# Splitting the first input load and the closing layer-norm group of a two-block graph-network kernel into smaller pieces across engines

A Trainium2 kernel in raw Bass, reviewed for correctness before it was run.

## The reference

~~~python
import numpy as np
import jax
import jax.numpy as jnp
def _softmax(x, axis=-1):
    return jax.nn.softmax(x, axis=axis)
def _gelu(x):
    return jax.nn.gelu(x, approximate=True)
def _silu(x):
    return jax.nn.silu(x)
def _sigmoid(x):
    return jax.nn.sigmoid(x)
def _layernorm(x, axis=-1, eps=1e-05):
    m = jnp.mean(x, axis=axis, keepdims=True)
    v = jnp.var(x, axis=axis, keepdims=True)
    return (x - m) / jnp.sqrt(v + eps)
def _scatter_add(tgt, idx, src, axis=0):
    return tgt.at[idx].add(src)
def _segment_sum(src, seg, n):
    return jax.ops.segment_sum(src, seg, n)
kernel_name = 'mk_adj_resnorm_d2_adj_r2_2b12ed'
def setup_inputs(seed: int=0):
    np.random.seed(seed)
    _w = jnp.asarray
    def _rec_inputs():
        import jax
        import jax.numpy as jnp
        _gk = jax.random.key(seed)
        x = -0.000929 + 1 * jax.random.normal(jax.random.fold_in(_gk, 1), (2048, 128), jnp.float32)
        _w = (1.0 + jnp.arange(2048, dtype=jnp.float32)) ** (-0.5)
        _w = _w / _w.mean()
        _pij = jnp.clip(0.000976562 * _w[:, None] * _w[None, :], 0.0, 1.0)
        _a = jax.random.uniform(jax.random.fold_in(_gk, 2), (2048, 2048)) < _pij
        _a = jnp.logical_or(_a, jnp.eye(2048, dtype=bool))
        _af = _a.astype(jnp.float32)
        _af = _af * jax.random.uniform(jax.random.fold_in(_gk, 3), (2048, 2048), jnp.float32, 0.05, 1)
        adj = _af
        return (x, adj)
    x, adj = _rec_inputs()
    def _L0_gnn_setup():
        import jax, jax.numpy as jnp
        import numpy as np
        N = 4096
        D = 128
        key = jax.random.key(seed)
        kx, ka, kw1, kw2 = jax.random.split(key, 4)
        x = jax.random.normal(kx, (N, D), dtype=jnp.float32)
        A = jax.random.uniform(ka, (N, N), dtype=jnp.float32)
        s = 0.05
        W1 = jax.random.normal(kw1, (D, D), dtype=jnp.float32) * s
        b1 = jnp.zeros((D,), dtype=jnp.float32)
        W2 = jax.random.normal(kw2, (D, D), dtype=jnp.float32) * s
        b2 = jnp.zeros((D,), dtype=jnp.float32)
        return {'x': x, 'A': A, 'W1': W1, 'b1': b1, 'W2': W2, 'b2': b2}
    _L0_gnn_all = _L0_gnn_setup()
    _L0_gnn_in = {k: v for k, v in _L0_gnn_all.items() if k in ('W1', 'b1', 'W2', 'b2')}
    del _L0_gnn_all
    def _L1_gnn_setup():
        import jax, jax.numpy as jnp
        import numpy as np
        N = 4096
        F_IN = 128
        FILTERS = 128
        EDGE_PROB = 0.004
        key = jax.random.key(seed)
        k_x, k_a, k_w1, k_w2, k_w3 = jax.random.split(key, 5)
        x = jax.random.normal(k_x, (N, F_IN), dtype=jnp.float32)
        A = (jax.random.uniform(k_a, (N, N)) < EDGE_PROB).astype(jnp.float32)
        scale = 1.0 / np.sqrt(F_IN)
        W1 = jax.random.normal(k_w1, (F_IN, FILTERS), dtype=jnp.float32) * scale
        W2 = jax.random.normal(k_w2, (F_IN, FILTERS), dtype=jnp.float32) * scale
        W3 = jax.random.normal(k_w3, (F_IN, FILTERS), dtype=jnp.float32) * scale
        return {'x': x, 'A': A, 'W1': W1, 'W2': W2, 'W3': W3}
    _L1_gnn_all = _L1_gnn_setup()
    _L1_gnn_in = {k: v for k, v in _L1_gnn_all.items() if k in ('W1', 'W2', 'W3')}
    del _L1_gnn_all
    return {'x': x, 'adj': adj, 'L0_gnn_W1': _L0_gnn_in['W1'], 'L0_gnn_b1': _L0_gnn_in['b1'], 'L0_gnn_W2': _L0_gnn_in['W2'], 'L0_gnn_b2': _L0_gnn_in['b2'], 'L1_gnn_W1': _L1_gnn_in['W1'], 'L1_gnn_W2': _L1_gnn_in['W2'], 'L1_gnn_W3': _L1_gnn_in['W3']}
def reference(x, adj, L0_gnn_W1, L0_gnn_b1, L0_gnn_W2, L0_gnn_b2, L1_gnn_W1, L1_gnn_W2, L1_gnn_W3):
    import jax
    import jax.numpy as jnp
    def _L0_gnn_ref(x, A, W1, b1, W2, b2):
        import jax, jax.numpy as jnp
        import numpy as np
        N = 4096
        D = 128
        h = jax.nn.relu(jnp.matmul(A, jnp.matmul(x, W1)) + b1)
        h = jax.nn.relu(jnp.matmul(A, jnp.matmul(h, W2)) + b2)
        return h
    def _L1_gnn_ref(x, A, W1, W2, W3):
        import jax, jax.numpy as jnp
        import numpy as np
        N = 4096
        F_IN = 128
        FILTERS = 128
        EDGE_PROB = 0.004
        A2 = A @ A
        A3 = A2 @ A
        f1 = A @ x @ W1
        f2 = A2 @ x @ W2
        f3 = A3 @ x @ W3
        return (f1 + f2 + f3) / 3.0
    x = _layernorm(x + _L0_gnn_ref(x, adj, L0_gnn_W1, L0_gnn_b1, L0_gnn_W2, L0_gnn_b2), axis=-1)
    x = _layernorm(x + _L1_gnn_ref(x, adj, L1_gnn_W1, L1_gnn_W2, L1_gnn_W3), axis=-1)
    return x
_drawn_inputs = setup_inputs
def setup_inputs(seed=0):
    import zlib
    import numpy as np
    out = dict(_drawn_inputs(seed))
    spreads = {'L0_gnn_b1': (0.0, 0.1), 'L0_gnn_b2': (0.0, 0.1)}
    factors = {}
    for name, (base, spread) in spreads.items():
        noise = np.random.default_rng([zlib.crc32(name.encode()), seed]).standard_normal(out[name].shape)
        drawn = base * np.exp(spread * noise) if base else spread * noise
        out[name] = jnp.asarray(drawn.astype(out[name].dtype))
    for name, factor in factors.items():
        out[name] = (out[name] * factor).astype(out[name].dtype)
    return out
~~~

## The kernel before

This version passed the check below.

~~~python
from contextlib import ExitStack
import concourse.bass as bass
from concourse import mybir
P = 128
N = 2048
D = 128
TILES = N // P
CHUNK = 512
CHUNKS = N // CHUNK
TPC = CHUNK // P
GROUPS = 4
STREAMED = TILES // GROUPS - 1
BLOCKS = GROUPS * STREAMED
RING = 4
HOPS = 5
NORMED = (1, 4)
HALVES = 2
EPS = 1e-5
WIDE = TILES
LIFTS = {2: 0, 3: 1}
X_GROUPS = ((0, 4), (4, 8), (8, 12), (12, 16))
X_SPLIT = (0, 0, 0, 3)
WARM = 12
IN_FLIGHT = 16
F32 = mybir.dt.float32
F32R = mybir.dt.float32r
ALU = mybir.AluOpType
ACT = mybir.ActivationFunctionType
W2, B1, B2 = 0, D, D + 1
V3 = B2 + 1
PARAMS = V3 + D
def streamed(k):
    return k % (STREAMED + 1) != STREAMED
ALL = range(TILES)
TURNS = {2: [(0, range(0, 8)), (1, range(0, 8)), (0, range(8, 12)), (1, range(8, 12)), (0, range(12, 16)),
             (1, range(12, 16)), (2, ALL), (3, ALL)]}
WIDE_AFTER = {(2, 0): 9, (2, 1): 11}
def tile_order(hop):
    return [(hop, c, k) for c, tiles in TURNS.get(hop, [(c, ALL) for c in range(CHUNKS)]) for k in tiles]
def first_of(hop, c):
    return next(k for _, chunk, k in tile_order(hop) if chunk == c)
def all_steps():
    order = [step for hop in range(HOPS) for step in tile_order(hop)]
    after = {order.index((hop, c, TILES - 1)) + WIDE_AFTER.get((hop, c), 5): (hop, c, WIDE)
             for hop in LIFTS for c in range(CHUNKS)}
    steps = []
    for at, step in enumerate(order):
        steps.append(step)
        if at in after:
            steps.append(after[at])
    return steps
STEPS = all_steps()
def end_of(hop, c):
    return STEPS.index((hop, c, TILES - 1)) + 1
def post_step(hop, c):
    return end_of(hop, c) + (8 if (hop, c) == (2, 1) else 4)
BEFORE = [0]
for _, _, _k in STEPS:
    BEFORE.append(BEFORE[-1] + streamed(_k))
ITEMS = BEFORE[-1]
CLOSE = {"stats": (1, 3), "moments": (2, 4), "shift": (4, 6), "apply": (5, 6, 7, 8), "high": 9, "low": 10}
WIDELY = {"stats": (2, 6), "moments": (4, 8), "shift": (6, 10), "apply": (7, 8, 11, 12), "high": 13, "low": 15}
OVERHANG = 12
LIFT_STEP = (1, 2, 0)
def evacuations(n):
    return [(hop, c) for hop in range(HOPS) for c in range(CHUNKS)
            if (hop, c) != (HOPS - 1, CHUNKS - 1) and BEFORE[end_of(hop, c)] + RING == n]
def norm_plan(hop, c):
    return CLOSE if hop == HOPS - 1 or c == CHUNKS - 1 else WIDELY
def norms(n, part, at=None):
    return [(hop, c) for later in range(OVERHANG + RING) for hop, c in posts(n, later) if hop in NORMED
            and later == (norm_plan(hop, c)[part] if at is None else norm_plan(hop, c)[part][at])]
def posts(n, later):
    return [(hop, c) for hop in range(HOPS) for c in range(CHUNKS)
            if (hop, c) != (HOPS - 1, CHUNKS - 1) and BEFORE[post_step(hop, c)] + RING + later == n]
def graph_layers(nc: bass.Bass, a_t, lead_in, x_rows, params, lifts, out_rows):
    with ExitStack() as ctx:
        place = [1152]
        def sb(name, shape, dt=F32):
            at = place[0]
            size = 4
            for n in shape[1:]:
                size *= n
            place[0] += (size + 31) // 32 * 32
            return nc.alloc_sbuf_tensor_at(name, shape, dt, offset=at)
        def psum(name, shape, dt=F32):
            return ctx.enter_context(nc.psum_tensor(name, shape, dt))
        def sem(name):
            return ctx.enter_context(nc.semaphore(name))
        adj = sb("adj", [P, CHUNKS, BLOCKS, CHUNK])
        lead_blocks = range(BLOCKS - 5, BLOCKS)
        lead = nc.alloc_sbuf_tensor_at("lead", [P, 1 + TILES, D], F32, offset=place[0] - len(lead_blocks) * CHUNK * 4)
        resident_high = sb("resident_high", [P, CHUNKS, GROUPS, CHUNK], F32R)
        resident_raw = nc.alloc_sbuf_tensor_at("resident_raw", [P, CHUNKS, GROUPS, CHUNK], F32, offset=place[0])
        resident_low = sb("resident_low", [P, CHUNKS, GROUPS, CHUNK], F32R)
        ring_high = sb("ring_high", [P, RING, CHUNK], F32R)
        ring_low = sb("ring_low", [P, RING, CHUNK], F32R)
        operand_high = sb("operand_high", [P, 2, TILES, D], F32R)
        operand_low = sb("operand_low", [P, 2, TILES, D], F32R)
        nodes = sb("nodes", [P, TILES, D])
        chunk_t = sb("chunk_t", [P, CHUNK])
        par = sb("par", [P, PARAMS])
        lift_high = sb("lift_high", [P, len(LIFTS), D], F32R)
        lift_raw = nc.alloc_sbuf_tensor_at("lift_raw", [P, len(LIFTS), D], F32, offset=place[0])
        lift_low = sb("lift_low", [P, len(LIFTS), D], F32R)
        ident = sb("ident", [P, P])
        stats = sb("stats", [P, TPC, 6])
        moments = sb("moments", [P, TPC, 2])
        variance = sb("variance", [P, TPC])
        exponent = sb("exponent", [P, TPC])
        rstd = sb("rstd", [P, TPC])
        shift = sb("shift", [P, TPC])
        filters = psum("filters", [P, CHUNKS, CHUNK])
        pair = psum("pair", [P, 2, CHUNK])
        turned = psum("turned", [P, TPC, D])
        weighted = psum("weighted", [P, TPC, D])
        adj_in = [[sem(f"adj_in{c}_{n}") for n in range(BLOCKS)] for c in range(CHUNKS)]
        resident_in = [[sem(f"resident_in{c}_{j}") for j in range(GROUPS)] for c in range(CHUNKS)]
        lead_sems = [sem(f"lead_in{g}") for g in range(len(X_GROUPS))]
        first_multiplied = sem("first_multiplied")
        x_in = sem("x_in")
        layer_0_in = sem("layer_0_in")
        lifts_in = sem("lifts_in")
        layer_1_in = sem("layer_1_in")
        warm_ready = sem("warm_ready")
        ident_zero = sem("ident_zero")
        ident_ready = sem("ident_ready")
        high_ready = sem("high_ready")
        low_ready = sem("low_ready")
        high_used = sem("high_used")
        low_used = sem("low_used")
        resident_high_ready = sem("resident_high_ready")
        resident_low_ready = sem("resident_low_ready")
        lift_high_ready = sem("lift_high_ready")
        lift_low_ready = sem("lift_low_ready")
        chunk_summed = sem("chunk_summed")
        chunk_evacuated = sem("chunk_evacuated")
        post_multiplied = sem("post_multiplied")
        operand_high_ready = sem("operand_high_ready")
        operand_low_ready = sem("operand_low_ready")
        residual_added = sem("residual_added")
        stats_ready = sem("stats_ready")
        moments_ready = sem("moments_ready")
        variance_ready = sem("variance_ready")
        exponent_ready = sem("exponent_ready")
        rstd_ready = sem("rstd_ready")
        shift_ready = sem("shift_ready")
        normalised = sem("normalised")
        last_normalised = sem("last_normalised")
        out_stored = sem("out_stored")
        block = ctx.enter_context(nc.Block())
        half_tiles = TPC // HALVES
        last_hop_groups = [slice(c * TPC, (c + 1) * TPC) for c in range(CHUNKS - 1)]
        last_hop_groups += [slice(t, t + half_tiles) for t in range(TILES - TPC, TILES, half_tiles)]
        last_banks = [weighted, turned]
        halves = [slice(h * half_tiles, (h + 1) * half_tiles) for h in range(HALVES)]
        whole_groups = len(NORMED) * CHUNKS - 1
        def sums_of(hop, c):
            if hop in (0, 1, 4):
                return filters[:, c, :]
            if hop == 2:
                return filters[:, 3, :] if c == 2 else pair[:, c % 3, :]
            return pair[:, (c + 1) % 2, :]
        def operands(hop, c):
            return len(X_GROUPS) + hop * CHUNKS + c + 1
        def residuals(hop, c):
            return NORMED.index(hop) * CHUNKS + c + 1
        def half_of(hop, c, half):
            return (residuals(hop, c) - 1) * HALVES + half
        def arrival(c, k):
            j, i = k // (STREAMED + 1), k % (STREAMED + 1)
            if i == STREAMED:
                return resident_in[c][j]
            return adj_in[c][j * STREAMED + i]
        def residents(c, k):
            order = tile_order(0)
            return sum(not streamed(tile) for _, _, tile in order[:order.index((0, c, k)) + 1])
        def product_of(g):
            if g < 2:
                return pair[:, g, :].rearrange("p (t d) -> p t d", d=D)
            return (turned if g == 2 else weighted)[:]
        @block.sync
        def _(sp):
            def load(c, k):
                j, i = k // (STREAMED + 1), k % (STREAMED + 1)
                if i == STREAMED:
                    sp.dma_start(resident_raw[:, c, j, :], a_t[c, :, k, :]).then_inc(arrival(c, k), 16)
                else:
                    sp.dma_start(adj[:, c, j * STREAMED + i, :], a_t[c, :, k, :]).then_inc(arrival(c, k), 16)
            for g in range(1, len(X_GROUPS)):
                part = slice(1 + X_GROUPS[g][0], 1 + X_GROUPS[g][1])
                sp.dma_start(lead[:, part, :], lead_in[:, part, :]).then_inc(lead_sems[g], 16)
            tiles = [(c, k) for hop, c, k in tile_order(0)]
            for n, (c, k) in enumerate(tiles):
                if n == 20:
                    sp.dma_start(par[:, W2:V3], params[:, W2:V3]).then_inc(layer_0_in, 16)
                if n >= IN_FLIGHT:
                    sp.wait_ge(arrival(*tiles[n - IN_FLIGHT]), 16)
                if c == CHUNKS - 1 and k // (STREAMED + 1) * STREAMED + k % (STREAMED + 1) == lead_blocks[0]:
                    sp.wait_ge(first_multiplied, len(X_GROUPS))
                load(c, k)
            sp.dma_start(nodes[:], x_rows[:]).then_inc(x_in, 16)
            sp.dma_start(lift_raw[:], lifts[:]).then_inc(lifts_in, 16)
            sp.dma_start(par[:, V3:], params[:, V3:]).then_inc(layer_1_in, 16)
            for n, tiles in enumerate(last_hop_groups):
                if n < CHUNKS - 1:
                    sp.wait_ge(normalised, (CHUNKS + n + 1) * TPC)
                else:
                    sp.wait_ge(last_normalised, n - CHUNKS + 2)
                sp.dma_start(out_rows[:, tiles, :], nodes[:, tiles, :]).then_inc(out_stored, 16)
            sp.wait_ge(out_stored, 16 * len(last_hop_groups))
        @block.gpsimd
        def _(pool):
            nc.gpsimd.memset(ident[:], 0.0).then_inc(ident_zero, 1)
            pool.wait_ge(ident_zero, 1)
            nc.gpsimd.affine_select(out=ident[:], in_=ident[:], compare_op=ALU.not_equal, fill=1.0, base=0,
                                    pattern=[[-1, P]], channel_multiplier=1).then_inc(ident_ready, 1)
            nc.gpsimd.memset(exponent[:], -0.5).then_inc(exponent_ready, 1)
            pool.wait_ge(exponent_ready, 1)
            for m in range((whole_groups + 1) * HALVES):
                n, half = m // HALVES, m % HALVES
                part = halves[half]
                if n:
                    pool.wait_ge(normalised, (n - 1) * TPC + (half + 1) * half_tiles)
                pool.wait_ge(variance_ready, m + 1)
                nc.gpsimd.tensor_tensor(rstd[:, part], variance[:, part], exponent[:, part], ALU.pow
                                        ).then_inc(rstd_ready, 1)
        @block.tensor
        def _(pe):
            def first_products(g):
                pe.wait_ge(lead_sems[g], 16)
                first, last = X_GROUPS[g]
                for t in range(first, last):
                    done = nc.tensor.matmul(product_of(g)[:, t - first, :], lead[:, 1 + t, :], lead[:, 0, :],
                                            start=True, stop=True)
                done.then_inc(first_multiplied, 1)
            def bank_free(hop, c):
                if hop == 0 and c == 0:
                    pe.wait_ge(operand_low_ready, len(X_GROUPS))
                elif hop in (0, 2, 3) and c > 0:
                    pe.wait_ge(operand_low_ready, operands(hop, c - 1))
                elif hop in NORMED and c > 0:
                    pe.wait_ge(residual_added, residuals(hop, c - 1))
                elif hop == 2:
                    pe.wait_ge(residual_added, CHUNKS)
            def post(hop, c):
                pe.wait_ge(chunk_evacuated, hop * CHUNKS + c + 1)
                if (hop, c) == (1, 0):
                    pe.wait_ge(ident_ready, 1)
                elif (hop, c) == (3, 0):
                    pe.wait_ge(layer_1_in, 16)
                elif (hop, c) == (0, 0):
                    pe.wait_ge(layer_0_in, 16)
                bank_free(hop, c)
                for t in range(TPC):
                    tile = chunk_t[:, t * P:(t + 1) * P]
                    if hop in (0, 3):
                        w = V3 if hop else W2
                        last = nc.tensor.matmul(weighted[:, t, :], tile, par[:, w:w + D], start=True, stop=True)
                    else:
                        last = nc.tensor.transpose(turned[:, t, :], tile, ident[:])
                last.then_inc(post_multiplied, 1)
            def tile_products(hop, c, k, n):
                j, i = k // (STREAMED + 1), k % (STREAMED + 1)
                if k == WIDE:
                    bank = filters[:, c, :]
                    y_high, y_low = lift_high[:, LIFTS[hop], :], lift_low[:, LIFTS[hop], :]
                    first, last = hop == 2, False
                    if (hop, c) == (2, 0):
                        pe.wait_ge(lift_low_ready, 1)
                else:
                    bank = sums_of(hop, c)
                    y_high, y_low = operand_high[:, hop % 2, k, :], operand_low[:, hop % 2, k, :]
                    first, last = k == first_of(hop, c) and hop != 4, k == TILES - 1
                if i < STREAMED:
                    a_high, a_low = ring_high[:, n % RING, :], ring_low[:, n % RING, :]
                    pe.wait_ge(high_ready, n + 1)
                else:
                    a_high, a_low = resident_high[:, c, j, :], resident_low[:, c, j, :]
                    if hop == 0:
                        pe.wait_ge(resident_high_ready, residents(c, k))
                nc.tensor.matmul(bank, y_low, a_high, start=first, stop=False)
                used = nc.tensor.matmul(bank, y_high, a_high, start=False, stop=False)
                if i < STREAMED:
                    used.then_inc(high_used, 1)
                    pe.wait_ge(low_ready, n + 1)
                elif hop == 0:
                    pe.wait_ge(resident_low_ready, residents(c, k))
                used = nc.tensor.matmul(bank, y_high, a_low, start=False, stop=last)
                if i < STREAMED:
                    used.then_inc(low_used, 1)
                if k == TILES - 1:
                    used.then_inc(chunk_summed, 1)
            def warm():
                nc.tensor.matmul(filters[:, 1, 0:P], chunk_t[:, 0:P], chunk_t[:, 0:P], start=True, stop=True)
            pe.wait_ge(warm_ready, 1)
            for _ in range(WARM):
                warm()
            for g in range(len(X_GROUPS)):
                first_products(g)
            n = 0
            known = [0] * HOPS
            for at, (hop, c, k) in enumerate(STEPS):
                for h in range(HOPS):
                    for chunk in range(CHUNKS):
                        if (h, chunk) != (HOPS - 1, CHUNKS - 1) and post_step(h, chunk) == at:
                            post(h, chunk)
                if hop == 0 and c == 0:
                    for g, (first, _) in enumerate(X_GROUPS):
                        if first == k:
                            pe.wait_ge(operand_low_ready, g + 1)
                elif k != WIDE and k // TPC >= known[hop]:
                    known[hop] = k // TPC + 1
                    pe.wait_ge(operand_low_ready, operands(hop - 1, k // TPC))
                tile_products(hop, c, k, n)
                n += streamed(k)
            pe.wait_ge(residual_added, residuals(HOPS - 1, CHUNKS - 2))
            for half in range(HALVES):
                bank = last_banks[half]
                tiles = last_hop_groups[CHUNKS - 1 + half]
                nc.tensor.matmul(bank[:, 0:half_tiles, :], ident[:], nodes[:, tiles, :], start=True, stop=False)
                pe.wait_ge(chunk_evacuated, HOPS * CHUNKS + half)
                for t in range(half_tiles):
                    k = half * half_tiles + t
                    last = nc.tensor.matmul(bank[:, t, :], chunk_t[:, k * P:(k + 1) * P], ident[:],
                                            start=False, stop=(t == half_tiles - 1))
                last.then_inc(post_multiplied, 1)
        @block.scalar
        def _(act):
            def evacuate(hop, c):
                act.wait_ge(chunk_summed, hop * CHUNKS + c + 1)
                if hop or c:
                    act.wait_ge(post_multiplied, hop * CHUNKS + c)
                if hop < 2:
                    if (hop, c) == (0, 0):
                        act.wait_ge(layer_0_in, 16)
                    b = B2 if hop else B1
                    nc.scalar.activation(chunk_t[:], sums_of(hop, c), ACT.Relu, bias=par[:, b:b + 1]
                                         ).then_inc(chunk_evacuated, 1)
                elif hop < 4:
                    nc.scalar.activation(chunk_t[:], sums_of(hop, c), ACT.Copy).then_inc(chunk_evacuated, 1)
                else:
                    nc.scalar.activation(chunk_t[:], sums_of(hop, c), ACT.Copy, scale=1.0 / 3.0
                                         ).then_inc(chunk_evacuated, 1)
            def operand_tiles(hop, c):
                part = slice(c * TPC, (c + 1) * TPC)
                if hop == 1:
                    act.wait_ge(normalised, (c + 1) * TPC)
                    source = nodes[:, part, :]
                else:
                    act.wait_ge(post_multiplied, hop * CHUNKS + c + 1)
                    source = turned[:] if hop == 2 else weighted[:]
                nc.scalar.activation(operand_high[:, (hop + 1) % 2, part, :], source, ACT.Copy
                                     ).then_inc(operand_high_ready, 1)
            def x_tiles(g):
                first, last = X_GROUPS[g]
                act.wait_ge(first_multiplied, g + 1)
                nc.scalar.activation(operand_high[:, 0, first:last, :], product_of(g), ACT.Copy
                                     ).then_inc(operand_high_ready, 1)
            def norm_apply(hop, c, t):
                tile = nodes[:, c * TPC + t, :]
                if t % half_tiles == 0:
                    act.wait_ge(shift_ready, half_of(hop, c, t // half_tiles) + 1)
                nc.scalar.activation(tile, tile, ACT.Identity, bias=shift[:, t:t + 1], scale=rstd[:, t:t + 1]
                                     ).then_inc(normalised, 1)
            def visits(n):
                for hop, c in evacuations(n):
                    evacuate(hop, c)
                for hop, c in posts(n, 0):
                    if hop in (0, 2, 3):
                        operand_tiles(hop, c)
                for t in range(TPC):
                    for hop, c in norms(n, "apply", t):
                        norm_apply(hop, c, t)
                for hop, c in norms(n, "high"):
                    if hop == 1:
                        operand_tiles(hop, c)
            first = slice(0, 1 + X_GROUPS[0][1])
            act.dma_start(lead[:, first, :], lead_in[:, first, :]).then_inc(lead_sems[0], 16)
            n = 0
            for at, (hop, c, k) in enumerate(STEPS):
                j, i = k // (STREAMED + 1), k % (STREAMED + 1)
                for g, step in enumerate(X_SPLIT):
                    if at == step:
                        x_tiles(g)
                if (hop, c, k) == LIFT_STEP:
                    act.wait_ge(lifts_in, 16)
                    nc.scalar.activation(lift_high[:], lift_raw[:], ACT.Copy).then_inc(lift_high_ready, 1)
                if i < STREAMED:
                    visits(n)
                    if n >= RING:
                        act.wait_ge(high_used, n - RING + 1)
                        act.wait_ge(low_ready, n - RING + 1)
                    if k == WIDE:
                        act.wait_ge(chunk_summed, hop * CHUNKS + c + 1)
                        source = sums_of(hop, c)
                    else:
                        if hop == 0:
                            act.wait_ge(arrival(c, k), 16)
                        source = adj[:, c, j * STREAMED + i, :]
                    nc.scalar.activation(ring_high[:, n % RING, :], source, ACT.Copy).then_inc(high_ready, 1)
                    n += 1
                elif hop == 0:
                    act.wait_ge(arrival(c, k), 16)
                    nc.scalar.activation(resident_high[:, c, j, :], resident_raw[:, c, j, :], ACT.Copy
                                         ).then_inc(resident_high_ready, 1)
            for n in range(ITEMS, ITEMS + OVERHANG):
                visits(n)
            act.wait_ge(chunk_summed, HOPS * CHUNKS)
            act.wait_ge(post_multiplied, HOPS * CHUNKS - 1)
            for half in range(HALVES):
                part = slice(half * half_tiles * P, (half + 1) * half_tiles * P)
                nc.scalar.activation(chunk_t[:, part], filters[:, CHUNKS - 1, part], ACT.Copy, scale=1.0 / 3.0
                                     ).then_inc(chunk_evacuated, 1)
        @block.vector
        def _(dve):
            def residual(hop, c):
                group = nodes[:, c * TPC:(c + 1) * TPC, :]
                dve.wait_ge(post_multiplied, hop * CHUNKS + c + 1)
                if (hop, c) == (1, 0):
                    dve.wait_ge(x_in, 16)
                elif (hop, c) == (4, 0):
                    dve.wait_ge(normalised, CHUNKS * TPC)
                nc.vector.tensor_tensor(group, turned[:], group, ALU.add).then_inc(residual_added, 1)
            def norm_stats(hop, c, half, rows):
                for t in range(half_tiles):
                    last = nc.vector.bn_stats(stats[:, half * half_tiles + t, :], rows[:, t, :])
                last.then_inc(stats_ready, 1)
            def norm_moments(hop, c, half):
                m = half_of(hop, c, half)
                part = halves[half]
                dve.wait_ge(stats_ready, m + 1)
                if m >= HALVES:
                    dve.wait_ge(shift_ready, m - HALVES + 1)
                for t in range(half_tiles):
                    t += half * half_tiles
                    last = nc.vector.bn_aggr(moments[:, t, :], stats[:, t, :])
                last.then_inc(moments_ready, 1)
                dve.wait_ge(moments_ready, m + 1)
                nc.vector.tensor_scalar(variance[:, part], moments[:, part, 1], EPS, None, ALU.add
                                        ).then_inc(variance_ready, 1)
            def norm_shift(hop, c, half):
                m = half_of(hop, c, half)
                part = halves[half]
                dve.wait_ge(rstd_ready, m + 1)
                if m >= HALVES:
                    dve.wait_ge(normalised, (m // HALVES - 1) * TPC + (half + 1) * half_tiles)
                nc.vector.scalar_tensor_tensor(shift[:, part], moments[:, part, 0], -1.0, rstd[:, part],
                                               ALU.mult, ALU.mult).then_inc(shift_ready, 1)
            def operand_tiles(hop, c):
                part = slice(c * TPC, (c + 1) * TPC)
                dve.wait_ge(operand_high_ready, operands(hop, c))
                high, low = operand_high[:, (hop + 1) % 2, part, :], operand_low[:, (hop + 1) % 2, part, :]
                source = {1: nodes[:, part, :], 2: turned[:]}.get(hop, weighted[:])
                nc.vector.tensor_tensor(low, source, high.bitcast(F32), ALU.subtract).then_inc(operand_low_ready, 1)
            def x_tiles(g):
                first, last = X_GROUPS[g]
                dve.wait_ge(operand_high_ready, g + 1)
                nc.vector.tensor_tensor(operand_low[:, 0, first:last, :], product_of(g),
                                        operand_high[:, 0, first:last, :].bitcast(F32), ALU.subtract
                                        ).then_inc(operand_low_ready, 1)
            def visits(n):
                for hop, c in posts(n, 0):
                    if hop in NORMED:
                        residual(hop, c)
                for hop, c in posts(n, 1):
                    if hop in (0, 2, 3):
                        operand_tiles(hop, c)
                for half in range(HALVES):
                    for hop, c in norms(n, "stats", half):
                        first = c * TPC + half * half_tiles
                        dve.wait_ge(residual_added, residuals(hop, c))
                        norm_stats(hop, c, half, nodes[:, first:first + half_tiles, :])
                    for hop, c in norms(n, "moments", half):
                        norm_moments(hop, c, half)
                    for hop, c in norms(n, "shift", half):
                        norm_shift(hop, c, half)
                for hop, c in norms(n, "low"):
                    if hop == 1:
                        operand_tiles(hop, c)
            nc.vector.memset(chunk_t[:, 0:P], 0.0).then_inc(warm_ready, 1)
            n = 0
            for at, (hop, c, k) in enumerate(STEPS):
                j, i = k // (STREAMED + 1), k % (STREAMED + 1)
                for g, step in enumerate(X_SPLIT):
                    if at == step:
                        x_tiles(g)
                if (hop, c, k) == LIFT_STEP:
                    dve.wait_ge(lift_high_ready, 1)
                    nc.vector.tensor_tensor(lift_low[:], lift_raw[:], lift_high[:].bitcast(F32), ALU.subtract
                                            ).then_inc(lift_low_ready, 1)
                if i < STREAMED:
                    visits(n)
                    if n >= RING:
                        dve.wait_ge(low_used, n - RING + 1)
                    dve.wait_ge(high_ready, n + 1)
                    source = sums_of(hop, c) if k == WIDE else adj[:, c, j * STREAMED + i, :]
                    nc.vector.tensor_tensor(ring_low[:, n % RING, :], source, ring_high[:, n % RING, :].bitcast(F32),
                                            ALU.subtract).then_inc(low_ready, 1)
                    n += 1
                elif hop == 0:
                    dve.wait_ge(resident_high_ready, residents(c, k))
                    nc.vector.tensor_tensor(resident_low[:, c, j, :], resident_raw[:, c, j, :],
                                            resident_high[:, c, j, :].bitcast(F32), ALU.subtract
                                            ).then_inc(resident_low_ready, 1)
            for n in range(ITEMS, ITEMS + OVERHANG):
                visits(n)
            hop, c = HOPS - 1, CHUNKS - 1
            for half in range(HALVES):
                dve.wait_ge(post_multiplied, HOPS * CHUNKS + half)
                norm_stats(hop, c, half, last_banks[half])
                norm_moments(hop, c, half)
            for half in range(HALVES):
                first = c * TPC + half * half_tiles
                dve.wait_ge(rstd_ready, half_of(hop, c, half) + 1)
                for t in range(half_tiles):
                    at = half * half_tiles + t
                    last = nc.vector.tensor_scalar(nodes[:, first + t, :], last_banks[half][:, t, :],
                                                   moments[:, at, 0:1], rstd[:, at:at + 1], ALU.subtract, ALU.mult)
                last.then_inc(last_normalised, 1)
def kernel(x, adj, L0_gnn_W1, L0_gnn_b1, L0_gnn_W2, L0_gnn_b2, L1_gnn_W1, L1_gnn_W2, L1_gnn_W3):
    import numpy as np
    import concourse.bacc as bacc
    from concourse.bass_utils import run_bass_kernel_spmd
    x, adj = np.asarray(x), np.asarray(adj)
    arrays = {
        "a_t": adj.reshape(CHUNKS, CHUNK, TILES, P).transpose(0, 3, 2, 1),
        "lead_in": np.concatenate([np.asarray(L0_gnn_W1)[:, None, :], x.T.reshape(D, TILES, P)], axis=1),
        "x_rows": x.reshape(TILES, P, D).transpose(1, 0, 2),
        "params": np.concatenate([np.asarray(L0_gnn_W2), np.asarray(L0_gnn_b1)[:, None],
                                  np.asarray(L0_gnn_b2)[:, None], np.asarray(L1_gnn_W3)], axis=1),
        "lifts": np.stack([np.asarray(L1_gnn_W1), np.asarray(L1_gnn_W2)], axis=1),
    }
    arrays = {name: np.ascontiguousarray(a) for name, a in arrays.items()}
    nc = bacc.Bacc("TRN2", target_bir_lowering=False, num_devices=1, dynamic_dma_scratch_size=1024)
    ins = [nc.dram_tensor(name, a.shape, F32, kind="ExternalInput").ap() for name, a in arrays.items()]
    out_rows = nc.dram_tensor("out_rows", (P, TILES, D), F32, kind="ExternalOutput").ap()
    graph_layers(nc, *ins, out_rows)
    r = run_bass_kernel_spmd(nc, [arrays], core_ids=[0])
    return np.asarray(r.results[0]["out_rows"]).transpose(1, 0, 2).reshape(N, D)
~~~

## The change

The change shortens the two ends of the kernel. At the head, a small load of W1 and two x tiles on the scalar queue lets the first products start early, with fewer warm-up matmuls and one x split moved a step later. At the tail, the last four node tiles become three pieces in three PSUM banks, with all residual matmuls issued before the last evacuation. The scalar engine normalises and stores the first piece while the vector engine finishes the other two.

~~~diff
--- before.py
+++ after.py
@@ -18,10 +18,11 @@
 EPS = 1e-5
 WIDE = TILES
 LIFTS = {2: 0, 3: 1}
 X_GROUPS = ((0, 4), (4, 8), (8, 12), (12, 16))
-X_SPLIT = (0, 0, 0, 3)
-WARM = 12
+X_SPLIT = (0, 0, 1, 3)
+LEAD = 2
+WARM = 7
 IN_FLIGHT = 16
 F32 = mybir.dt.float32
 F32R = mybir.dt.float32r
 ALU = mybir.AluOpType
@@ -59,8 +60,9 @@
     BEFORE.append(BEFORE[-1] + streamed(_k))
 ITEMS = BEFORE[-1]
 CLOSE = {"stats": (1, 3), "moments": (2, 4), "shift": (4, 6), "apply": (5, 6, 7, 8), "high": 9, "low": 10}
 WIDELY = {"stats": (2, 6), "moments": (4, 8), "shift": (6, 10), "apply": (7, 8, 11, 12), "high": 13, "low": 15}
+PIECES = (slice(0, 2), slice(2, 3), slice(3, 4))
 OVERHANG = 12
 LIFT_STEP = (1, 2, 0)
 def evacuations(n):
     return [(hop, c) for hop in range(HOPS) for c in range(CHUNKS)
@@ -115,8 +117,9 @@
         turned = psum("turned", [P, TPC, D])
         weighted = psum("weighted", [P, TPC, D])
         adj_in = [[sem(f"adj_in{c}_{n}") for n in range(BLOCKS)] for c in range(CHUNKS)]
         resident_in = [[sem(f"resident_in{c}_{j}") for j in range(GROUPS)] for c in range(CHUNKS)]
+        lead_first = sem("lead_first")
         lead_sems = [sem(f"lead_in{g}") for g in range(len(X_GROUPS))]
         first_multiplied = sem("first_multiplied")
         x_in = sem("x_in")
         layer_0_in = sem("layer_0_in")
@@ -149,11 +152,8 @@
         last_normalised = sem("last_normalised")
         out_stored = sem("out_stored")
         block = ctx.enter_context(nc.Block())
         half_tiles = TPC // HALVES
-        last_hop_groups = [slice(c * TPC, (c + 1) * TPC) for c in range(CHUNKS - 1)]
-        last_hop_groups += [slice(t, t + half_tiles) for t in range(TILES - TPC, TILES, half_tiles)]
-        last_banks = [weighted, turned]
         halves = [slice(h * half_tiles, (h + 1) * half_tiles) for h in range(HALVES)]
         whole_groups = len(NORMED) * CHUNKS - 1
         def sums_of(hop, c):
             if hop in (0, 1, 4):
@@ -164,8 +164,14 @@
         def operands(hop, c):
             return len(X_GROUPS) + hop * CHUNKS + c + 1
         def residuals(hop, c):
             return NORMED.index(hop) * CHUNKS + c + 1
+        def piece_bank(piece):
+            if piece == 2:
+                return pair[:, 0, 0:D].rearrange("p (t d) -> p t d", d=D)
+            return weighted[:, 0:half_tiles, :] if piece == 0 else turned[:, 0:1, :]
+        def last_tiles(piece):
+            return slice(TILES - TPC + PIECES[piece].start, TILES - TPC + PIECES[piece].stop)
         def half_of(hop, c, half):
             return (residuals(hop, c) - 1) * HALVES + half
         def arrival(c, k):
             j, i = k // (STREAMED + 1), k % (STREAMED + 1)
@@ -186,10 +192,10 @@
                 if i == STREAMED:
                     sp.dma_start(resident_raw[:, c, j, :], a_t[c, :, k, :]).then_inc(arrival(c, k), 16)
                 else:
                     sp.dma_start(adj[:, c, j * STREAMED + i, :], a_t[c, :, k, :]).then_inc(arrival(c, k), 16)
-            for g in range(1, len(X_GROUPS)):
-                part = slice(1 + X_GROUPS[g][0], 1 + X_GROUPS[g][1])
+            for g, (first, last) in enumerate(X_GROUPS):
+                part = slice(1 + (first or LEAD), 1 + last)
                 sp.dma_start(lead[:, part, :], lead_in[:, part, :]).then_inc(lead_sems[g], 16)
             tiles = [(c, k) for hop, c, k in tile_order(0)]
             for n, (c, k) in enumerate(tiles):
                 if n == 20:
@@ -201,37 +207,47 @@
                 load(c, k)
             sp.dma_start(nodes[:], x_rows[:]).then_inc(x_in, 16)
             sp.dma_start(lift_raw[:], lifts[:]).then_inc(lifts_in, 16)
             sp.dma_start(par[:, V3:], params[:, V3:]).then_inc(layer_1_in, 16)
-            for n, tiles in enumerate(last_hop_groups):
-                if n < CHUNKS - 1:
-                    sp.wait_ge(normalised, (CHUNKS + n + 1) * TPC)
-                else:
-                    sp.wait_ge(last_normalised, n - CHUNKS + 2)
+            for c in range(CHUNKS - 1):
+                tiles = slice(c * TPC, (c + 1) * TPC)
+                sp.wait_ge(normalised, (CHUNKS + c + 1) * TPC)
                 sp.dma_start(out_rows[:, tiles, :], nodes[:, tiles, :]).then_inc(out_stored, 16)
-            sp.wait_ge(out_stored, 16 * len(last_hop_groups))
+            for piece in range(1, len(PIECES)):
+                tiles = last_tiles(piece)
+                sp.wait_ge(last_normalised, piece)
+                sp.dma_start(out_rows[:, tiles, :], nodes[:, tiles, :]).then_inc(out_stored, 16)
+            sp.wait_ge(out_stored, 16 * (CHUNKS - 1 + len(PIECES)))
         @block.gpsimd
         def _(pool):
             nc.gpsimd.memset(ident[:], 0.0).then_inc(ident_zero, 1)
             pool.wait_ge(ident_zero, 1)
             nc.gpsimd.affine_select(out=ident[:], in_=ident[:], compare_op=ALU.not_equal, fill=1.0, base=0,
                                     pattern=[[-1, P]], channel_multiplier=1).then_inc(ident_ready, 1)
             nc.gpsimd.memset(exponent[:], -0.5).then_inc(exponent_ready, 1)
             pool.wait_ge(exponent_ready, 1)
-            for m in range((whole_groups + 1) * HALVES):
+            for m in range(whole_groups * HALVES):
                 n, half = m // HALVES, m % HALVES
                 part = halves[half]
                 if n:
                     pool.wait_ge(normalised, (n - 1) * TPC + (half + 1) * half_tiles)
                 pool.wait_ge(variance_ready, m + 1)
                 nc.gpsimd.tensor_tensor(rstd[:, part], variance[:, part], exponent[:, part], ALU.pow
                                         ).then_inc(rstd_ready, 1)
+            pool.wait_ge(normalised, whole_groups * TPC)
+            for piece, part in enumerate(PIECES):
+                pool.wait_ge(variance_ready, whole_groups * HALVES + piece + 1)
+                nc.gpsimd.tensor_tensor(rstd[:, part], variance[:, part], exponent[:, part], ALU.pow
+                                        ).then_inc(rstd_ready, 1)
         @block.tensor
         def _(pe):
             def first_products(g):
-                pe.wait_ge(lead_sems[g], 16)
                 first, last = X_GROUPS[g]
                 for t in range(first, last):
+                    if t == 0:
+                        pe.wait_ge(lead_first, 16)
+                    if t == (first or LEAD):
+                        pe.wait_ge(lead_sems[g], 16)
                     done = nc.tensor.matmul(product_of(g)[:, t - first, :], lead[:, 1 + t, :], lead[:, 0, :],
                                             start=True, stop=True)
                 done.then_inc(first_multiplied, 1)
             def bank_free(hop, c):
@@ -314,17 +330,15 @@
                     pe.wait_ge(operand_low_ready, operands(hop - 1, k // TPC))
                 tile_products(hop, c, k, n)
                 n += streamed(k)
             pe.wait_ge(residual_added, residuals(HOPS - 1, CHUNKS - 2))
-            for half in range(HALVES):
-                bank = last_banks[half]
-                tiles = last_hop_groups[CHUNKS - 1 + half]
-                nc.tensor.matmul(bank[:, 0:half_tiles, :], ident[:], nodes[:, tiles, :], start=True, stop=False)
-                pe.wait_ge(chunk_evacuated, HOPS * CHUNKS + half)
-                for t in range(half_tiles):
-                    k = half * half_tiles + t
-                    last = nc.tensor.matmul(bank[:, t, :], chunk_t[:, k * P:(k + 1) * P], ident[:],
-                                            start=False, stop=(t == half_tiles - 1))
+            for piece in range(len(PIECES)):
+                nc.tensor.matmul(piece_bank(piece), ident[:], nodes[:, last_tiles(piece), :], start=True, stop=False)
+            for piece, part in enumerate(PIECES):
+                pe.wait_ge(chunk_evacuated, HOPS * CHUNKS + part.start // half_tiles)
+                for t in range(part.start, part.stop):
+                    last = nc.tensor.matmul(piece_bank(piece)[:, t - part.start, :], chunk_t[:, t * P:(t + 1) * P],
+                                            ident[:], start=False, stop=(t == part.stop - 1))
                 last.then_inc(post_multiplied, 1)
         @block.scalar
         def _(act):
             def evacuate(hop, c):
@@ -374,10 +388,10 @@
                         norm_apply(hop, c, t)
                 for hop, c in norms(n, "high"):
                     if hop == 1:
                         operand_tiles(hop, c)
-            first = slice(0, 1 + X_GROUPS[0][1])
-            act.dma_start(lead[:, first, :], lead_in[:, first, :]).then_inc(lead_sems[0], 16)
+            first = slice(0, 1 + LEAD)
+            act.dma_start(lead[:, first, :], lead_in[:, first, :]).then_inc(lead_first, 16)
             n = 0
             for at, (hop, c, k) in enumerate(STEPS):
                 j, i = k // (STREAMED + 1), k % (STREAMED + 1)
                 for g, step in enumerate(X_SPLIT):
@@ -411,8 +425,15 @@
             for half in range(HALVES):
                 part = slice(half * half_tiles * P, (half + 1) * half_tiles * P)
                 nc.scalar.activation(chunk_t[:, part], filters[:, CHUNKS - 1, part], ACT.Copy, scale=1.0 / 3.0
                                      ).then_inc(chunk_evacuated, 1)
+            act.wait_ge(shift_ready, whole_groups * HALVES + 1)
+            for t in range(half_tiles):
+                nc.scalar.activation(nodes[:, TILES - TPC + t, :], weighted[:, t, :], ACT.Identity, bias=shift[:, t:t + 1],
+                                     scale=rstd[:, t:t + 1]).then_inc(normalised, 1)
+            tiles = last_tiles(0)
+            act.wait_ge(normalised, whole_groups * TPC + half_tiles)
+            act.dma_start(out_rows[:, tiles, :], nodes[:, tiles, :]).then_inc(out_stored, 16)
         @block.vector
         def _(dve):
             def residual(hop, c):
                 group = nodes[:, c * TPC:(c + 1) * TPC, :]
@@ -504,21 +525,29 @@
                                             resident_high[:, c, j, :].bitcast(F32), ALU.subtract
                                             ).then_inc(resident_low_ready, 1)
             for n in range(ITEMS, ITEMS + OVERHANG):
                 visits(n)
-            hop, c = HOPS - 1, CHUNKS - 1
-            for half in range(HALVES):
-                dve.wait_ge(post_multiplied, HOPS * CHUNKS + half)
-                norm_stats(hop, c, half, last_banks[half])
-                norm_moments(hop, c, half)
-            for half in range(HALVES):
-                first = c * TPC + half * half_tiles
-                dve.wait_ge(rstd_ready, half_of(hop, c, half) + 1)
-                for t in range(half_tiles):
-                    at = half * half_tiles + t
-                    last = nc.vector.tensor_scalar(nodes[:, first + t, :], last_banks[half][:, t, :],
-                                                   moments[:, at, 0:1], rstd[:, at:at + 1], ALU.subtract, ALU.mult)
-                last.then_inc(last_normalised, 1)
+            done = HOPS * CHUNKS - 1
+            for piece, part in enumerate(PIECES):
+                m = whole_groups * HALVES + piece
+                dve.wait_ge(post_multiplied, done + piece + 1)
+                for t in range(part.start, part.stop):
+                    last = nc.vector.bn_stats(stats[:, t, :], piece_bank(piece)[:, t - part.start, :])
+                last.then_inc(stats_ready, 1)
+                dve.wait_ge(shift_ready, whole_groups * HALVES)
+                dve.wait_ge(stats_ready, m + 1)
+                for t in range(part.start, part.stop):
+                    last = nc.vector.bn_aggr(moments[:, t, :], stats[:, t, :])
+                last.then_inc(moments_ready, 1)
+                dve.wait_ge(moments_ready, m + 1)
+                nc.vector.tensor_scalar(variance[:, part], moments[:, part, 1], EPS, None, ALU.add
+                                        ).then_inc(variance_ready, 1)
+            norm_shift(HOPS - 1, CHUNKS - 1, 0)
+            for piece in range(1, len(PIECES)):
+                t = PIECES[piece].start
+                dve.wait_ge(rstd_ready, whole_groups * HALVES + piece + 1)
+                nc.vector.tensor_scalar(nodes[:, TILES - TPC + t, :], piece_bank(piece)[:, 0, :], moments[:, t, 0:1],
+                                        rstd[:, t:t + 1], ALU.subtract, ALU.mult).then_inc(last_normalised, 1)
 def kernel(x, adj, L0_gnn_W1, L0_gnn_b1, L0_gnn_W2, L0_gnn_b2, L1_gnn_W1, L1_gnn_W2, L1_gnn_W3):
     import numpy as np
     import concourse.bacc as bacc
     from concourse.bass_utils import run_bass_kernel_spmd
~~~

## The check

The check is the build for the chip, then a run in the instruction-level simulator with its race detector on. The run must end, and the outputs must be finite and agree with the reference within bounds. The ways it can end:

A. it passes
B. a data race: two accesses to the same memory (SBUF, PSUM or DRAM) that nothing orders, a PSUM bank conflict among them
C. a semaphore race: a wait that different increments can meet, or an increment or clear that is not ordered with a wait and can change what the wait sees
D. deadlock or hang: instructions wait on each other for ever, whether the build finds the cycle, the simulator stops, or the run times out
E. NaN or inf turns up in an output or on the way
F. wrong values: finite, but they differ from the reference by more than the check allows
G. a read of memory that was never written or still holds another tile's data, or an access out of bounds
H. the build refuses the kernel: no space, an operand or instruction that the hardware rules do not allow, or a check of the builder such as low-precision accumulation
I. the chip stops the program with an error

## The review, before the run

**Head load.** ACT loads `lead[:, 0:3]` on `lead_first`. SP loads tiles 3:5 on `lead_sems[0]`, because `first or LEAD` gives 2, then the other groups. PE waits `lead_first` at t=0 and `lead_sems[0]` at t=2, so W1 and every x tile are covered. The adjacency blocks that alias `lead` are still loaded only after `sp.wait_ge(first_multiplied, len(X_GROUPS))`. That wait follows all lead reads and, through PE, all five lead DMAs.

**X_SPLIT.** Group 2 moves to step 1 on both ACT and DVE. The order of `operand_high_ready` and `operand_low_ready` is unchanged. PE needs group 2 only at k=8. The first ring wait comes at item 4 and needs only PE's step 0, so no cycle forms. Fewer warm matmuls change no semaphore.

**Tail banks.** The pieces use `weighted`, `turned` and `pair[:, 0]`, which are three separate 2 KiB zero regions, so three open groups cannot clear each other's bits.
- `turned`: its last reader is `residual(4,2)`, covered by waiting `residual_added` for 7.
- `weighted`: its last readers are the hop 3 operand tiles. PE waited `operand_low_ready` for 20 during hop 4.
- `pair[:, 0]`: this is the new user and the least obvious one. Hop 3 maps c=1 and c=3 to it. The readers of (3,3) are the evacuation, where PE waited `chunk_evacuated` in `post(3,3)`, and the WIDE step's ACT and DVE reads. PE waits `high_ready` and `low_ready` for those inside hop 4. Hop 4 sums into `filters`, so the bank is free.

The early `nodes[:, 12:16]` reads follow `residual_added`. Its first hop 4 increment waited for `normalised` 16.

**Counts** (`whole_groups` = 7).
- `chunk_evacuated`: 19, then 20 and 21. The pieces wait 20, 21, 21, from start // 2 = 0, 1, 1.
- `post_multiplied`: 19, then 20 to 22. DVE waits exactly these.
- `stats_ready`, `moments_ready`, `variance_ready`, `rstd_ready`: 14, then 15 to 17. Every wait matches.
- `shift_ready`: `norm_shift(4,3,0)` has m=14 and raises it to 15, which ACT waits for.
- `normalised`: 28, then 30. ACT waits 30 before its store.
- `last_normalised`: 1 and 2.
- `out_stored`: three stores plus two on SP and one on ACT make 96, equal to the only wait.

**Scratch reuse.**
- `stats`: each earlier `bn_aggr` was followed by a `moments_ready` wait.
- `moments` and `variance`: `dve.wait_ge(shift_ready, whole_groups * HALVES)` means the earlier shifts, and the pool reads behind them, are finished.
- `rstd`: the pool waits `normalised` 28, past every ACT read of the old values. The three pieces then write disjoint columns.
- `shift[:, 0:2]`: `norm_shift` waits `normalised` 26, past both old readers.

**Concurrent accesses in the tail.** ACT reads `weighted` only after `shift_ready` 15, so after DVE's `bn_stats` and PE's last write to that bank. DVE then reads `turned` and `pair`, so no two engines share a bank. ACT writes node tiles 12 and 13 while DVE writes 14 and 15. PE's residual reads of all four precede the `post_multiplied` increments behind both writers.

**Deadlock.** ACT evacuates both halves before it waits on the shift. DVE finishes all three pieces' moments before it waits on `rstd`. The pool's wait for 28 is met by ACT's overhang visits, before ACT's tail. SP's waits point only backwards.

**Shapes and numerics.** `pair[:, 0, 0:D]` rearranges to [P, 1, D], matching `nodes[:, 15:16, :]`. Chunk columns `t * P` map to node tile 12+t. Piece 0 uses x·rstd − mean·rstd, the form already used for the other groups. Nothing is read unwritten, and no name survives from the removed `last_banks` or `last_hop_groups`.

The place that deserves least trust is `pair[:, 0]` in the tail, then `out_stored` raised from two queues. The first is closed by the WIDE waits, the second by a single wait for the full total.

A 91%, B 3%, C 2%, D 1%, E 0.5%, F 1%, G 0.5%, H 1%, I 0%

Forecast: A

## The result

The version passed the check. It also gave the right result on a Trainium2 chip.

## An earlier try

An earlier version of this change failed with a data race:

~~~text
PsumBankConflict: PSUM bank conflict (core 0): Activation READ(filters) and the earlier PE WRITE(filters) both use PSUM bank 3, partitions 0-31, and nothing orders them: the earlier instruction is PE instruction #1089 and engine Activation is only synchronized with PE instructions through #1083. Two engines may not access one 2048-byte PSUM bank within the same 32-partition quadrant at the same time, reads included and whether or not their bytes overlap (here partitions 0-127 on PE and 0-127 on Activation): the bank is one single-ported RAM per partition and the hardware does not arbitrate. On trn2 the NEFF runs to completion and NRT reports TRAINIUM_NC_ERROR_TYPE_PSUM_COLLISION (NRT_EXEC_COMPLETED_WITH_ERR, code 1004), a colliding read can return corrupted data and a colliding Activation or DVE write is mostly dropped; measured for every pairing of a PE write, an Activation read or write and a DVE read or write in one block, clean across quadrants and across banks. Order the two with a semaphore wait, or put them on different banks. (neuron-cc's scheduler fences such pairs, in a pass concourse does not run; Tile serializes the accesses to each PSUM bank.)
[cut]
~~~

From that version to this one:

~~~diff
--- before.py
+++ after.py
@@ -61,18 +61,13 @@
 ITEMS = BEFORE[-1]
 CLOSE = {"stats": (1, 3), "moments": (2, 4), "shift": (4, 6), "apply": (5, 6, 7, 8), "high": 9, "low": 10}
 WIDELY = {"stats": (2, 6), "moments": (4, 8), "shift": (6, 10), "apply": (7, 8, 11, 12), "high": 13, "low": 15}
-TIGHTLY = {"stats": (1, 4), "moments": (2, 5), "shift": (4, 7), "apply": (5, 6, 8, 8), "high": 9, "low": 9}
 PIECES = (slice(0, 2), slice(2, 3), slice(3, 4))
-BY_HALVES = range(TILES - TPC, TILES)
-FIRST_TURNED = TILES - 3
 OVERHANG = 12
 LIFT_STEP = (1, 2, 0)
 def evacuations(n):
     return [(hop, c) for hop in range(HOPS) for c in range(CHUNKS)
             if (hop, c) != (HOPS - 1, CHUNKS - 1) and BEFORE[end_of(hop, c)] + RING == n]
 def norm_plan(hop, c):
-    if (hop, c) == (HOPS - 1, CHUNKS - 2):
-        return TIGHTLY
     return CLOSE if hop == HOPS - 1 or c == CHUNKS - 1 else WIDELY
 def norms(n, part, at=None):
     return [(hop, c) for later in range(OVERHANG + RING) for hop, c in posts(n, later) if hop in NORMED
@@ -154,7 +149,6 @@
         rstd_ready = sem("rstd_ready")
         shift_ready = sem("shift_ready")
         normalised = sem("normalised")
-        half_summed = sem("half_summed")
         last_normalised = sem("last_normalised")
         out_stored = sem("out_stored")
         block = ctx.enter_context(nc.Block())
@@ -171,6 +165,10 @@
             return len(X_GROUPS) + hop * CHUNKS + c + 1
         def residuals(hop, c):
             return NORMED.index(hop) * CHUNKS + c + 1
+        def piece_bank(piece):
+            if piece == 2:
+                return pair[:, 0, 0:D].rearrange("p (t d) -> p t d", d=D)
+            return weighted[:, 0:half_tiles, :] if piece == 0 else turned[:, 0:1, :]
         def last_tiles(piece):
             return slice(TILES - TPC + PIECES[piece].start, TILES - TPC + PIECES[piece].stop)
         def half_of(hop, c, half):
@@ -318,7 +316,7 @@
                 first_products(g)
             n = 0
             known = [0] * HOPS
-            for at, (hop, c, k) in enumerate(STEPS[:-len(BY_HALVES)]):
+            for at, (hop, c, k) in enumerate(STEPS):
                 for h in range(HOPS):
                     for chunk in range(CHUNKS):
                         if (h, chunk) != (HOPS - 1, CHUNKS - 1) and post_step(h, chunk) == at:
@@ -332,39 +330,15 @@
                     pe.wait_ge(operand_low_ready, operands(hop - 1, k // TPC))
                 tile_products(hop, c, k, n)
                 n += streamed(k)
-            pe.wait_ge(operand_low_ready, operands(HOPS - 2, CHUNKS - 1))
-            for half in range(HALVES):
-                columns = slice(half * half_tiles * P, (half + 1) * half_tiles * P)
-                bank = filters[:, CHUNKS - 1, columns]
-                for k in BY_HALVES:
-                    y_high, y_low = operand_high[:, 0, k, :], operand_low[:, 0, k, :]
-                    item = n + k - BY_HALVES[0]
-                    if streamed(k):
-                        a_high, a_low = ring_high[:, item % RING, columns], ring_low[:, item % RING, columns]
-                    else:
-                        a_high = resident_high[:, CHUNKS - 1, GROUPS - 1, columns]
-                        a_low = resident_low[:, CHUNKS - 1, GROUPS - 1, columns]
-                    if half == 0 and streamed(k):
-                        pe.wait_ge(high_ready, item + 1)
-                    nc.tensor.matmul(bank, y_low, a_high, start=False, stop=False)
-                    nc.tensor.matmul(bank, y_high, a_high, start=False, stop=False)
-                    if half == 0 and streamed(k):
-                        pe.wait_ge(low_ready, item + 1)
-                    last = nc.tensor.matmul(bank, y_high, a_low, start=False, stop=(half == HALVES - 1 and k == TILES - 1))
-                    if half and k == FIRST_TURNED:
-                        pe.wait_ge(chunk_evacuated, HOPS * CHUNKS)
-                        for t in range(half_tiles):
-                            turn = nc.tensor.transpose(weighted[:, t, :], chunk_t[:, t * P:(t + 1) * P], ident[:])
-                        turn.then_inc(post_multiplied, 1)
-                last.then_inc(half_summed, 1)
             pe.wait_ge(residual_added, residuals(HOPS - 1, CHUNKS - 2))
-            tiles = slice(TILES - half_tiles, TILES)
-            nc.tensor.matmul(turned[:, 0:half_tiles, :], ident[:], nodes[:, tiles, :], start=True, stop=False)
-            pe.wait_ge(chunk_evacuated, HOPS * CHUNKS + 1)
-            for t in range(half_tiles):
-                k = half_tiles + t
-                nc.tensor.matmul(turned[:, t, :], chunk_t[:, k * P:(k + 1) * P], ident[:], start=False,
-                                 stop=(t == half_tiles - 1)).then_inc(post_multiplied, 1)
+            for piece in range(len(PIECES)):
+                nc.tensor.matmul(piece_bank(piece), ident[:], nodes[:, last_tiles(piece), :], start=True, stop=False)
+            for piece, part in enumerate(PIECES):
+                pe.wait_ge(chunk_evacuated, HOPS * CHUNKS + part.start // half_tiles)
+                for t in range(part.start, part.stop):
+                    last = nc.tensor.matmul(piece_bank(piece)[:, t - part.start, :], chunk_t[:, t * P:(t + 1) * P],
+                                            ident[:], start=False, stop=(t == part.stop - 1))
+                last.then_inc(post_multiplied, 1)
         @block.scalar
         def _(act):
             def evacuate(hop, c):
@@ -446,14 +420,16 @@
                                          ).then_inc(resident_high_ready, 1)
             for n in range(ITEMS, ITEMS + OVERHANG):
                 visits(n)
+            act.wait_ge(chunk_summed, HOPS * CHUNKS)
             act.wait_ge(post_multiplied, HOPS * CHUNKS - 1)
             for half in range(HALVES):
                 part = slice(half * half_tiles * P, (half + 1) * half_tiles * P)
-                act.wait_ge(half_summed, half + 1)
                 nc.scalar.activation(chunk_t[:, part], filters[:, CHUNKS - 1, part], ACT.Copy, scale=1.0 / 3.0
                                      ).then_inc(chunk_evacuated, 1)
+            act.wait_ge(shift_ready, whole_groups * HALVES + 1)
             for t in range(half_tiles):
-                norm_apply(HOPS - 1, CHUNKS - 1, t)
+                nc.scalar.activation(nodes[:, TILES - TPC + t, :], weighted[:, t, :], ACT.Identity, bias=shift[:, t:t + 1],
+                                     scale=rstd[:, t:t + 1]).then_inc(normalised, 1)
             tiles = last_tiles(0)
             act.wait_ge(normalised, whole_groups * TPC + half_tiles)
             act.dma_start(out_rows[:, tiles, :], nodes[:, tiles, :]).then_inc(out_stored, 16)
@@ -551,19 +527,11 @@
             for n in range(ITEMS, ITEMS + OVERHANG):
                 visits(n)
             done = HOPS * CHUNKS - 1
-            first_half = nodes[:, last_tiles(0), :]
-            dve.wait_ge(post_multiplied, done + 1)
-            nc.vector.tensor_tensor(first_half, weighted[:, 0:half_tiles, :], first_half, ALU.add
-                                    ).then_inc(residual_added, 1)
             for piece, part in enumerate(PIECES):
                 m = whole_groups * HALVES + piece
-                if piece == 0:
-                    dve.wait_ge(residual_added, len(NORMED) * CHUNKS)
-                else:
-                    dve.wait_ge(post_multiplied, done + piece + 1)
+                dve.wait_ge(post_multiplied, done + piece + 1)
                 for t in range(part.start, part.stop):
-                    rows = nodes[:, TILES - TPC + t, :] if piece == 0 else turned[:, t - half_tiles, :]
-                    last = nc.vector.bn_stats(stats[:, t, :], rows)
+                    last = nc.vector.bn_stats(stats[:, t, :], piece_bank(piece)[:, t - part.start, :])
                 last.then_inc(stats_ready, 1)
                 dve.wait_ge(shift_ready, whole_groups * HALVES)
                 dve.wait_ge(stats_ready, m + 1)
@@ -577,7 +545,7 @@
             for piece in range(1, len(PIECES)):
                 t = PIECES[piece].start
                 dve.wait_ge(rstd_ready, whole_groups * HALVES + piece + 1)
-                nc.vector.tensor_scalar(nodes[:, TILES - TPC + t, :], turned[:, t - half_tiles, :], moments[:, t, 0:1],
+                nc.vector.tensor_scalar(nodes[:, TILES - TPC + t, :], piece_bank(piece)[:, 0, :], moments[:, t, 0:1],
                                         rstd[:, t:t + 1], ALU.subtract, ALU.mult).then_inc(last_normalised, 1)
 def kernel(x, adj, L0_gnn_W1, L0_gnn_b1, L0_gnn_W2, L0_gnn_b2, L1_gnn_W1, L1_gnn_W2, L1_gnn_W3):
     import numpy as np
~~~

## Why

**`filters` bank 3 at the final evacuation.** The earlier try decides this place. It split the last four adjacency tiles by column halves of `filters[:, CHUNKS - 1, columns]`. ACT began reading after `act.wait_ge(half_summed, half + 1)`. PE then went on writing the other columns of the same bank, and the detector reported "PSUM bank 3" with ACT synchronised only "through #1083" while the conflicting PE write was "#1089". That it was the first half's read is an inference: the second half's wait comes after PE's last write to that bank.

The present version waits `act.wait_ge(chunk_summed, HOPS * CHUNKS)`, which is 20. The twentieth increment sits on PE's last matmul of the last hop's last chunk. After it PE writes only `weighted`, `turned` and `pair[:, 0]`. ACT may therefore evacuate `filters` in two halves while PE works, because the banks differ.

**Three groups open at once.** All three residual matmuls run with `start=True, stop=False` before any transposed chunk is added. The Trainium skill's PSUM page says a starting matmul clears the written-bits of its whole bank in the quadrants it touches. `piece_bank` gives each piece its own bank, so each later `start=False` matmul still finds its bits set.

Had piece 2 used `turned[:, 1:2, :]`, its start would have cleared piece 1's bits. On the chip the addition for piece 1 would then have overwritten the residual and given finite wrong values. DVE's `bn_stats` on piece 1 could also have met PE's write for piece 2 in one bank. Not run.

**Reuse of `pair[:, 0]`.** Its last writer before the tail is hop 3, chunk 3. ACT's evacuation of it is covered by `pe.wait_ge(chunk_evacuated, hop * CHUNKS + c + 1)` in `post(3, 3)`. The WIDE step's ACT and DVE reads are covered by PE's `high_ready` and `low_ready` waits for that item during hop 4. Hop 4 sums into `filters` only.

**Reuse of `weighted` and `turned`.** `operand_low_ready` reaching 20 frees `weighted`, and PE waits for it in hop 4. `pe.wait_ge(residual_added, residuals(HOPS - 1, CHUNKS - 2))` waits for 7 and frees `turned`.

**Two readers of `weighted`.** DVE reads it for statistics and ACT for the normalisation. ACT waits `act.wait_ge(shift_ready, whole_groups * HALVES + 1)`, which is 15. `norm_shift` raises it to 15 only after DVE's statistics. Without that wait ACT could read scale and shift too early and share the bank with DVE. Not run.

**Scratch columns and counts.** The pieces cover columns 0:2, 2:3 and 3:4. `pool.wait_ge(normalised, whole_groups * TPC)` waits for 28, past ACT's uses of the old `rstd`. `dve.wait_ge(shift_ready, whole_groups * HALVES)` waits for 14, past the uses of the old `moments` and `variance`. Statistics, variance and `rstd` then count 15, 16 and 17. `out_stored` collects six stores, which is the 96 that SP waits for. Had ACT's store been left out of the code but not the total, SP would wait for ever. Not run.

**Head.** The wait on `lead_first` at t = 0 and on `lead_sems[0]` at t = 2 cover the split first load. The aliasing adjacency loads still wait for all four product groups.

**What is not settled.** The pass does not isolate any one wait as necessary, since no run of this version leaves one out. The earlier try's report is cut and names one conflict. That version also put two tiles in `turned` with an increment per tile, which by reading looks like a second conflict, but no shown text reports it. No timing is shown.

## On a chip

This version also gave the right result on a Trainium2 chip, so the stated outcome covers more than the simulator pass. That says nothing of speed, and it is not proof that every bank is ordered: the skill's PSUM page says a collision neither stalls nor is arbitrated, and accesses near the edge of an overlap can return wrong data without an error.

## The review in hindsight

The forecast was right. The deciding step was "three separate 2 KiB zero regions, so three open groups cannot clear each other's bits", together with tracing each bank's last readers. `pair[:, 0]` was named the least obvious reuse and closed through the WIDE step's ring waits. The counts 15 to 17, 28 to 30 and 96 all match the code.

There is one real gap. The paragraph "Concurrent accesses in the tail" covers `weighted`, `turned` and `pair`, but does not close ACT's two-part read of `filters[:, CHUNKS - 1, part]`. The review's "Counts" list gives the `chunk_evacuated` increments, not the wait before them. That bank is where the earlier try failed. The unchanged line `act.wait_ge(chunk_summed, HOPS * CHUNKS)` closes it, and should have been quoted beside the others.

## What to carry to other kernels

When an evacuation or reduction is cut into pieces so that engines overlap, check PSUM by bank and quadrant, not by column: a reader released after half of a bank's columns conflicts with PE still writing the other half. Give each piece that must overlap its own bank, which also keeps one group's start from clearing another's written-bits. For a bank borrowed at the tail, find every last reader of its earlier use and the wait that covers it, then recount each semaphore whose number of increments per group has changed.
